# A change to a kernel

A Trainium2 kernel in raw Bass. Each change is traced through the code before it is run; then its result is given, and at the end why.

## The inputs

From the reference program:

~~~python
kernel_name = 'mk_gnn_preln_d4_gnn_r8_953ea3'
~~~

The reference program's inputs, by name, type and shape:

~~~text
x: float32 [12500, 16]
src: int32 [400000]
dst: int32 [400000]
edge_attr_8: float32 [400000, 8]
node_vec1: float32 [12500, 1]
L0_gnn_W1: float32 [16, 96]
L0_gnn_a_src1: float32 [3, 32]
L0_gnn_a_dst1: float32 [3, 32]
L0_gnn_b1: float32 [96]
L0_gnn_W2: float32 [96, 32]
L0_gnn_a_src2: float32 [1, 32]
L0_gnn_a_dst2: float32 [1, 32]
L0_gnn_b2: float32 [32]
L0_gnn_Wf: float32 [32, 16]
L0_gnn_bf: float32 [16]
L1_gnn_W1: float32 [64, 32]
L1_gnn_b1: float32 [64]
L1_gnn_W2: float32 [16, 64]
L1_gnn_b2: float32 [16]
L2_gnn_W_msg_tp: float32 [16, 8, 16]
L2_gnn_W_msg_lin: float32 [16, 16]
L2_gnn_W_upd_tp: float32 [16, 16, 16]
L2_gnn_W_upd_lin: float32 [16, 16]
L3_gnn_pre_w1: float32 [16, 256]
L3_gnn_pre_b1: float32 [256]
L3_gnn_pre_w2: float32 [256, 256]
L3_gnn_pre_b2: float32 [256]
L3_gnn_conv_w: float32 [256, 256]
L3_gnn_conv_b: float32 [256]
L3_gnn_post_w1: float32 [512, 256]
L3_gnn_post_b1: float32 [256]
L3_gnn_post_w2: float32 [256, 16]
L3_gnn_post_b2: float32 [16]
~~~

## The kernel

This version passes the check below. Parts that the changes do not touch are left out, as marked.

~~~python
from contextlib import ExitStack
import concourse.bass as bass
from concourse import mybir
F32 = mybir.dt.float32
I32 = mybir.dt.int32
BF16 = mybir.dt.bfloat16
F16 = mybir.dt.float16
ALU = mybir.AluOpType
ACT = mybir.ActivationFunctionType
AX = mybir.AxisListType
ds = bass.ds
P = 128
# ... lines 13 to 24 left out
HID = 256
# ... lines 26 to 35 left out
def bcast(ap, shape):
    return ap.to_broadcast(shape)
class Chain:
    def __init__(self, eng, sem, base=0):
        self.eng, self.sem, self.base, self.n = eng, sem, base, 0
# ... lines 41 to 57 left out
class Kernel:
# ... lines 59 to 62 left out
    def sb(self, name, shape, dt=F32, ctx=None):
        self.uid += 1
        return (ctx or self.ctx).enter_context(self.nc.sbuf_tensor(f"{name}_{self.uid}", shape, dt))
# ... lines 66 to 68 left out
    def sem(self, name, ctx):
        self.uid += 1
        s = ctx.enter_context(self.nc.semaphore(f"{name}_{self.uid}"))
        if s.num in self.sem_seen:
            self.sem_old.append(s)
        self.sem_seen.add(s.num)
        return s
# ... lines 76 to 86 left out
    def setup(self):
        nc, t = self.nc, self.t
        sb = self.sb
# ... lines 90 to 104 left out
        self.tail = sb("last_rows", [P, HID])
# ... lines 106 to 985 left out
    def layer0(self):
        nc, t = self.nc, self.t
        F2 = 32
        with ExitStack() as c:
# ... lines 990 to 998 left out
            s_w, s_v, s_z = (self.sem(n, c) for n in ("weights_in", "dve_chain", "cleared"))
            row = lambda ap, n, p: bcast(ap.rearrange("(a n) -> a n", a=1), [p, n])
            with self.block() as block:
                @block.sync
                def _(sp):
# ... lines 1004 to 1011 left out
                    for dst, src in loads:
                        sp.dma_start(dst, src).then_inc(s_w, 16)
                    sp.wait_ge(s_w, 16 * len(loads))
# ... lines 1015 to 1062 left out
            s_b = self.sem("biased", c)
            with self.block() as block:
                @block.vector
                def _(v):
                    v.tensor_tensor(S2, S2, bcast(b2[:].unsqueeze(1), [P, NT, F2]), ALU.add).then_inc(s_b, 1)
# ... lines 1068 to 1075 left out
        sb, sem = (lambda n, s, d=F32: self.sb(n, s, d, c)), (lambda n: self.sem(n, c))
# ... lines 1077 to 1115 left out
        sb, sem = (lambda n, s, d=F32: self.sb(n, s, d, c)), (lambda n: self.sem(n, c))
# ... lines 1117 to 1263 left out
    def layer1(self):
# ... lines 1265 to 1267 left out
        with ExitStack() as c:
# ... lines 1269 to 1276 left out
            with ExitStack() as c2:
# ... lines 1278 to 1281 left out
                s_w, s_v, s_z, s_a, s_x = (self.sem(n, c2) for n in ("weights_in", "dve_chain", "cleared", "degree_ready", "root_ready"))
                with self.block() as block:
# ... lines 1284 to 1303 left out
                    def _(sp):
# ... lines 1305 to 1321 left out
                        with nc.allow_non_contiguous_dma(reason="small weights, transposed as they are loaded"):
                            for dst, src in loads:
                                sp.dma_start(dst, src).then_inc(s_w, 16)
                        sp.wait_ge(s_w, 16 * len(loads))
# ... lines 1326 to 1657 left out
    def layer2(self):
# ... lines 1659 to 1661 left out
        with ExitStack() as c:
# ... lines 1663 to 1667 left out
            with ExitStack() as c2:
                T17 = self.sb("T17", [P, NT, W], F32, c2)
                s_w, s_v = (self.sem(n, c2) for n in ("weights_in", "dve_chain"))
# ... lines 1671 to 1673 left out
                with self.block() as block:
                    @block.sync
                    def _(sp):
                        for dst, src in loads:
                            sp.dma_start(dst, src).then_inc(s_w, 16)
                        sp.wait_ge(s_w, 16 * len(loads))
                    @block.vector
                    def _(v):
# ... lines 1682 to 1684 left out
                        v.wait_ge(s_w, 16 * len(loads))
# ... lines 1686 to 1882 left out
                            v.wait_ge(s_vt, k * 2 - 1)
                            v.tensor_tensor(o.E8[:], bcast(self.iota_f[:, 0:8].unsqueeze(1), [P, o.mt, 8]),
                                            bcast(o.H8[:].unsqueeze(2), [P, o.mt, 8]), ALU.is_equal).then_inc(s_vt, 1)
                            v.wait_ge(s_vt, k * 2)
                            self.split(v, w, VT[:], parts)
                        else:
                            v.sem_inc(s_v, 2 * PARTS - 1)
                            w.n += 2 * PARTS - 1
                        self.src_bits(v, w, o, srcc[:, SC:CH], b)
                        for q in range(GR):
                            n = min(4, CH - 4 * q)
                            r = (b + q) % 2
                            if not first(k, 1) or q >= 2:
                                v.wait_ge(s_t, k * GR + (q - 1))
                            v.tensor_tensor(PM[r][:, 0:n], bcast(XF[b][:, 4 * q:4 * q + n, :].unsqueeze(3), [P, n, D, NE_]),
                                            bcast(EA[b][:, 4 * q:4 * q + n, :].unsqueeze(2), [P, n, D, NE_]), ALU.mult).then_inc(s_pm, 1)
                            for g in range(GS):
                                if need[g] == q:
                                    self.equal(v, o, k, b, g)
                            if not first(k, 1):
                                for i in tiles[q]:
                                    if i % ACCS == 0:
                                        self.lane_values(v, o, k - 1, 1 - b, i // ACCS, parts)
                                    self.onehot_dve(v, o, k - 1, 1 - b, i)
                        v.wait_ge(s_pm, k * GR + GR)
                        v.sem_inc(s_used, 1)
                        if first(k, 1):
                            K[0] = w.n
                        assert w.n == K[0]
                    chunks(v, NCH, 3, compute)
                    k, b = NCH - 1, (NCH - 1) % 2
                    v.wait_ge(s_ms, NCH * GR)
                    v.tensor_copy(VT[:], VAL[:, SC:CH, :]).then_inc(s_vt, 1)
                    v.wait_ge(s_vt, NCH * 2 - 1)
                    v.tensor_tensor(o.E8[:], bcast(self.iota_f[:, 0:8].unsqueeze(1), [P, o.mt, 8]),
                                    bcast(o.H8[:].unsqueeze(2), [P, o.mt, 8]), ALU.is_equal).then_inc(s_vt, 1)
                    v.wait_ge(s_vt, NCH * 2)
                    last = Chain(v, s_v, w0.n + NCH * K[0])
                    self.split(v, last, VT[:], parts)
                    for i in range(MT2):
                        if i % ACCS == 0:
                            self.lane_values(v, o, k, b, i // ACCS, parts)
                        self.onehot_dve(v, o, k, b, i)
                    self.keep_sums(v, o, keep, turn)
    def layer3(self):
        nc, t = self.nc, self.t
        with ExitStack() as c:
            sb = lambda n, s: self.sb(n, s, F32, c)
            self.qtab = self.dram("message_table", (NP, HID))
            self.hidden = self.dram("hidden", (NT // 2, P, 2 * 2 * P))
            rows = [self.dram(f"message_rows{h}", (E + 1, HID // 2)) for h in range(2)]
            b = {n: sb(n, [P, 2]) for n in ("pre_b1", "pre_b2", "post_b1")}
            rowb = {"conv_b": sb("conv_b", [1, HID]), "post_b2": sb("post_b2", [1, D])}
            ones = sb("ones", [1, P])
            pw2 = sb("post_w2", [P, 2, D])
            s_w, s_o = self.sem("weights_in", c), self.sem("ones_ready", c)
            halves = lambda ap: ap.rearrange("(k p) m -> p k m", p=P)
            with self.block() as block:
                @block.sync
                def _(sp):
                    loads = [(b[n][:], t[f"L3_gnn_{n}"].rearrange("(m p) -> p m", p=P)) for n in b]
                    loads += [(rowb[n][:], t[f"L3_gnn_{n}"].rearrange("(a n) -> a n", a=1)) for n in rowb]
                    loads.append((pw2[:], halves(t["L3_gnn_post_w2"])))
                    with nc.allow_non_contiguous_dma(reason="small biases, a value per partition"):
                        for dst, src in loads:
                            sp.dma_start(dst, src).then_inc(s_w, 16)
                    sp.wait_ge(s_w, 16 * len(loads))
                @block.vector
                def _(v):
                    v.memset(ones[:], 1.0).then_inc(s_o, 1)
            self.message_table(b, rowb, ones)
            self.message_sums(rows, b, rowb, ones)
            self.output(b, rowb, ones, pw2, rows)
    def message_table(self, b, rowb, ones):
        nc, t = self.nc, self.t
        groups = NT // 2
        with ExitStack() as c:
            sb, sem, ps = (lambda n, s: self.sb(n, s, F32, c)), (lambda n: self.sem(n, c)), (lambda n: self.ps(n, [P, 2, 2 * P], c))
            w1 = sb("pre_w1", [D, HID])
            w2 = sb("pre_w2", [P, 2, HID])
# ... lines 1963 to 1968 stand in the diff
            p0, p1, p2, p3 = (ps(f"ps{i}") for i in range(4))
            s_w, s_s, s_p, s_t, s_h, s_1, s_a1, s_2, s_a2, s_3, s_q = (sem(n) for n in (
                "weights_in", "staged", "pe_passed", "transposed", "hT_copied", "first_ready", "hidden1_ready", "second_ready",
                "hidden2_ready", "conv_ready", "messages_ready"))
            s_sp = sem("sp_passed")
            s_ho = [sem(f"hidden_out{i}") for i in range(2)]
            s_qo = [sem(f"messages_out{i}") for i in range(2)]
            halves = lambda ap: ap.rearrange("(k p) m -> p k m", p=P)
            tabv = self.qtab.rearrange("(p t) w -> p t w", p=P)
            hidv = self.hidden.rearrange("g p x -> p g x")
            with self.block() as block:
                @block.sync
# ... lines 1981 to 1986 stand in the diff
                        sp.sem_inc(s_sp, 1)
                        sp.dma_start(hidv[:, ds(at, 1), :], a2[i][:].rearrange("p m n -> p (m n)").unsqueeze(1)).then_inc(s_ho[i], 16)
                        sp.wait_ge(s_q, n_q)
                        sp.sem_inc(s_sp, 1)
                        sp.dma_start(tabv[:, ds(at2, 2), :], q[i][:]).then_inc(s_qo[i], 16)
                    chunks(sp, groups, 3, store)
                    for i in range(2):
                        n = (groups + 1 - i) // 2
                        sp.wait_ge(s_ho[i], 16 * n)
                        sp.wait_ge(s_qo[i], 16 * n)
                @block.gpsimd
                def _(pool):
                    def stage(g, i):
                        if not first(g, 2):
                            pool.wait_ge(s_t, g - 1)
                        pool.tensor_copy(xs[i][:], self.H[:, ds(g * 2, 2), :]).then_inc(s_s, 1)
# ... lines 2003 to 2009 stand in the diff
                            pe.wait_ge(s_h, g)
                        pe.sem_inc(s_p, 1)
                        for j in range(2):
                            last = pe.transpose(p0[0:D, 0, j * P:(j + 1) * P], xs[i][:, j, :], self.ident[:])
                        last.then_inc(s_t, 1)
                    def one(g):
                        pe.wait_ge(s_h, g + 1)
                        if not first(g, 1):
                            pe.wait_ge(s_a1, 2 * g)
                        for m in range(2):
                            last = pe.matmul(p1[:, m, :], w1[:, m * P:(m + 1) * P], hT[:], start=True, stop=True)
                        last.then_inc(s_1, 1)
                    def product(g, i):
                        more = not (isinstance(g, int) and g == groups - 1)
                        if more:
                            turn(g + 1, 1 - i)
                        pe.wait_ge(s_a1, 2 * g + 2)
                        if not first(g, 1):
                            pe.wait_ge(s_a2, 2 * g)
                        for m in range(2):
                            for k in range(2):
                                last = pe.matmul(p2[:, m, :], w2[:, k, m * P:(m + 1) * P], a1[:, k, :], start=k == 0, stop=k == 1)
                        last.then_inc(s_2, 1)
                        if more:
                            one(g + 1)
                        pe.wait_ge(s_a2, 2 * g + 2)
                        if not first(g, 1):
# ... lines 2037 to 2044 stand in the diff
                    chunks(pe, groups, 2, product, tail=1)
                @block.scalar
                def _(a):
                    def copy(g, i):
                        a.wait_ge(s_t, g + 1)
                        if not first(g, 1):
                            a.wait_ge(s_1, g)
                        nc.scalar.activation(hT[:], p0[0:D, 0, :], ACT.Copy).then_inc(s_h, 1)
                        a.wait_ge(s_1, g + 1)
                        if not first(g, 1):
                            a.wait_ge(s_2, g)
                        for m in range(2):
                            nc.scalar.activation(a1[:, m, :], p1[:, m, :], ACT.Relu, bias=b["pre_b1"][:, m:m + 1]).then_inc(s_a1, 1)
# ... lines 2058 to 2063 stand in the diff
                            v.wait_ge(s_ho[i], (g - i) * 8)
                            v.wait_ge(s_3, g - 1)
                        for m in range(2):
                            v.tensor_scalar(a2[i][:, m, :], p2[:, m, :], b["pre_b2"][:, m:m + 1], None, ALU.add).then_inc(s_a2, 1)
# ... lines 2068 to 2074 stand in the diff
        RING = 4
        count = EP // SUB
        HALF = HID // 2
        PX, HB = 6, 3
        PC = SUB - PX
        HE = HB * P
        FIRST = CODES // 2 + 1
        assert PX == 2 * HB and (count - RING - 1) % RING == 0
        with ExitStack() as c:
            sb, sem = (lambda n, s, d=F32: self.sb(n, s, d, c)), (lambda n: self.sem(n, c))
            IX = [sb(f"src_index{b}", [P, SUB], I32) for b in range(RING)]
            G = [sb(f"gathered{b}", [P, SUB, HID]) for b in range(RING)]
            SM = [sb(f"same{b}", [P, SUB]) for b in range(RING)]
            TB = sb("table_parts", [P, PARTS, CODES, P], BF16)
            CO = sb("code_onehot", [P, CODES, PX * P], BF16)
            CR = [sb(f"code_rows{i}", [P, PX, 2, P], F16) for i in range(2)]
            MK = [sb(f"masked{h}", [P, HE]) for h in range(2)]
            HS = [sb(f"hidden{h}", [P, 2, HE]) for h in range(2)]
            W1R = sb("pre_w1_by_lane", [P, HID])
            w2, wc, WC = (sb(n, [P, 2, HID]) for n in ("pre_w2", "conv_w", "edge_w"))
            brow, bpart, bsel = sb("edge_b", [PARTS, HID]), sb("edge_b_parts", [PARTS, PARTS, HID], BF16), sb("edge_b_rows", [PARTS, 2, HID], BF16)
            one16 = sb("ones_bf", [PARTS, P], BF16)
            cid, cidi = sb("code_of", [P, CODES]), sb("code_of_int", [P, CODES], I32)
            hid, hidi = sb("lane_of", [P, 1]), sb("lane_of_int", [P, 1], I32)
            TF = G[RING - 1][:].rearrange("p c f -> p (c f)")[:, 0:CODES * P].rearrange("p (t x) -> p t x", t=CODES)
            w2T = HS[0][:].rearrange("p k e -> p (k e)")[:, 0:4 * P]
            gp = [self.ps(f"lanes_ps{h}", [P, 512], c) for h in range(2)]
            hp = [self.ps(f"hidden_ps{m}", [P, 512], c) for m in range(2)]
            op = [[self.ps(f"message_ps{h}_{i}", [P, 512], c) for i in range(2)] for h in range(2)]
            s_ix = [sem(f"index_in{b}") for b in range(RING)]
            s_o = [sem(f"rows_out{b}") for b in range(RING)]
            s_g = [self.dsem(f"gathered{b}") for b in range(RING)]
            s_cr = [sem(f"code_rows_in{i}") for i in range(2)]
            s_v, s_done, s_pass, s_sp = sem("dve_chain"), sem("rows_ready"), sem("pool_passed"), sem("sp_passed")
            (s_io, s_tz, s_fo, s_tf, s_tb, s_w, s_wp, s_wk, s_og, s_gp, s_mk, s_hid, s_re, s_out, s_ev) = (sem(x) for x in (
                "iota", "table_cleared", "features_out", "table_in", "table_split", "weights_in", "weights_multiplied", "weights_copied",
                "codes_ready", "lanes_ready", "masked_ready", "hidden_ready", "hidden_copied", "messages_ready", "messages_copied"))
            srcv = self.t["src"].rearrange("(p c) -> p c", p=P)
            outv = [r[0:E, :].rearrange("(p c) w -> p c w", p=P) for r in rows]
            crow = self.code_rows.rearrange("(o c) x -> o c x", o=1)
            feat = self.dram("edge_features", (NP, D))
            halves = lambda ap: ap.rearrange("(k p) m -> p k m", p=P)
            peel = RING
            turn = lambda k, b, per: (k // RING + 1) * per if isinstance(k, int) else k * (per // RING) + (per - b * (per // RING))
            last_k = lambda k: isinstance(k, int) and k == count - 1
            with self.block() as block:
                @block.sync
                def _(sp):
                    def prepare():
                        sp.dma_start(feat.rearrange("(p t) d -> p t d", p=P), self.H[:]).then_inc(s_fo, 16)
                        for dst, src in ((w2[:], halves(t["L3_gnn_pre_w2"])), (wc[:], halves(t["L3_gnn_conv_w"]))):
                            sp.dma_start(dst, src).then_inc(s_w, 16)
                        for h in range(8):
                            sp.dma_start(W1R[h * D:(h + 1) * D, :], t["L3_gnn_pre_w1"]).then_inc(s_w, 16)
                        sp.wait_ge(s_fo, 16)
                        sp.wait_ge(s_tz, 1)
                        for t_ in range(CODES):
                            m = min(P, Q8 - t_ * P)
                            sp.dma_start(TF[0:m, t_, :].rearrange("p (h f) -> p h f", f=D),
                                         feat[t_ * 8 * P:(t_ * P + m) * 8, :].rearrange("(p h) f -> p h f", h=8)).then_inc(s_tf, 16)
                    def load(k, b):
                        at, stored, done = held(sp, k * SUB, turn(k, b, 32) - 32, k - (RING - 2))
                        if not first(k, RING):
                            sp.wait_ge(s_o[b], stored)
                            sp.sem_inc(s_sp, 1)
                            sp.wait_ge(s_done, done)
                            sp.sem_inc(s_sp, 1)
                        elif k == RING - 1:
                            sp.wait_ge(s_tb, 1)
                        sp.dma_start(IX[b][:], srcv[:, ds(at, SUB)]).then_inc(s_ix[b], 16)
                        if first(k, 1):
                            prepare()
                            return
                        at, masked = held(sp, k * SUB + PC, 2 * k - 4)
                        if not first(k, 3):
                            sp.wait_ge(s_mk, masked)
                            sp.sem_inc(s_sp, 1)
                        sp.dma_start(CR[b % 2][:].rearrange("p c a e -> p c (a e)"),
                                     bcast(crow[:, ds(at, PX), :], [P, PX, 2 * P])).then_inc(s_cr[b % 2], 16)
                    chunks(sp, count, peel, load, RING, 1)
# ... lines 2155 to 2166 left out
                def _(v):
# ... lines 2168 to 2187 left out
                    w0(v.tensor_copy(bsel[:], bcast(brow[:].unsqueeze(1), [PARTS, 2, HID])))
# ... lines 2189 to 2229 left out
                def _(pe):
                    pe.wait_ge(s_w, 16 * 10)
# ... lines 2232 to 2235 left out
                    for j in range(2):
                        pe.matmul(op[0][1][0:PARTS, 0:HID], bcast(b1["pre_b2"][:, j:j + 1], [P, PARTS]), wc[:, j, :], start=j == 0, stop=False)
                    pe.matmul(op[0][1][0:PARTS, 0:HID], ones[0:1, 0:PARTS], rowb["conv_b"][:], start=False, stop=True)
                    pe.wait_ge(s_wk, 1)
                    for k in range(2):
                        for j in range(2):
                            last = pe.matmul(op[0][0][:, k * HID:(k + 1) * HID], w2T[:, (2 * j + k) * P:(2 * j + k + 1) * P], wc[:, j, :],
# ... lines 2243 to 2246 left out
                    def pick(k, b):
# ... lines 2248 to 2265 left out
                        for h in range(2):
# ... lines 2267 to 2269 left out
                            for j in range(HB):
                                to = op[h][j // 2][:, j % 2 * HID:(j % 2 + 1) * HID]
                                for m in range(2):
                                    pe.matmul(to, HS[h][:, m, j * P:(j + 1) * P], WC[:, m, :], start=m == 0 and j != 1, stop=False, skip_group_check=True)
                                if j:
                                    n = 2 if j == 1 else 1
                                    last = pe.matmul(op[h][j // 2][:, 0:n * HID], one16[:], bsel[:, 0:n, :], start=False, stop=True,
# ... lines 2277 to 2280 left out
                def _(a):
# ... lines 2282 to 2284 left out
                    nc.scalar.activation(brow[:], op[0][1][0:PARTS, 0:HID], ACT.Copy)
                    nc.scalar.activation(WC[:].rearrange("p k m -> p (k m)"), op[0][0][:], ACT.Copy).then_inc(s_wk, 1)
                    def store(k, b):
                        at = k * SUB if isinstance(k, int) else a.snap(k * SUB)
                        nb = (b + 1) % RING
                        if not last_k(k):
# ... lines 2291 to 2297 left out
                            for h in range(2):
# ... lines 2299 to 2305 left out
                                nc.scalar.activation(G[nb][:, col:col + 2, :], op[h][0][:].rearrange("p (a f) -> p a f", f=HID), ACT.Relu)
                                nc.scalar.activation(G[nb][:, col + 2, :], op[h][1][:, 0:HID], ACT.Relu).then_inc(s_ev, 1)
# ... lines 2308 to 2315 left out
    def output(self, b, rowb, ones, pw2, rows):
        nc, t = self.nc, self.t
        groups = NT // 2
        with ExitStack() as c:
            sb, sem, ps = (lambda n, s, d=F32: self.sb(n, s, d, c)), (lambda n: self.sem(n, c)), (lambda n: self.ps(n, [P, 2, 2 * P], c))
            w1 = sb("post_w1", [P, 4, HID])
            EI = [sb(f"end_index{i}", [P, 2], I32) for i in range(2)]
            AG = [sb(f"sums{i}", [P, 2, HID]) for i in range(2)]
# ... lines 2324 to 2328 left out
            s_w, s_ei, s_t, s_aT, s_1, s_z, s_2, s_th, s_x, s_out, s_p = (sem(n) for n in (
# ... lines 2330 to 2335 left out
            with self.block() as block:
                @block.sync
                def _(sp):
                    sp.dma_start(w1[:], t["L3_gnn_post_w1"].rearrange("(k p) m -> p k m", p=P)).then_inc(s_w, 16)
# ... lines 2340 to 2365 left out
                def _(pe):
                    pe.wait_ge(s_w, 16)
# ... lines 2368 to 2375 left out
                    def product(g, i):
# ... lines 2377 to 2390 left out
                        for j in range(2):
                            for k in range(2):
                                pe.matmul(p2[:, 0, j * D:(j + 1) * D], z[:, k, j * P:(j + 1) * P], pw2[:, k, :], start=k == 0, stop=False)
                            last = pe.matmul(p2[:, 0, j * D:(j + 1) * D], ones[:], rowb["post_b2"][:], start=False, stop=True)
# ... lines 2395 to 2432 left out
_INS = ['x', 'src', 'dst', 'edge_attr_8', 'L0_gnn_W1', 'L0_gnn_a_src1', 'L0_gnn_a_dst1', 'L0_gnn_b1', 'L0_gnn_W2',
        'L0_gnn_a_src2', 'L0_gnn_a_dst2', 'L0_gnn_b2', 'L0_gnn_Wf', 'L0_gnn_bf', 'L1_gnn_W1', 'L1_gnn_b1', 'L1_gnn_W2',
        'L1_gnn_b2', 'L2_gnn_W_msg_tp', 'L2_gnn_W_msg_lin', 'L2_gnn_W_upd_tp', 'L2_gnn_W_upd_lin', 'L3_gnn_pre_w1',
        'L3_gnn_pre_b1', 'L3_gnn_pre_w2', 'L3_gnn_pre_b2', 'L3_gnn_conv_w', 'L3_gnn_conv_b', 'L3_gnn_post_w1',
# ... lines 2437 to 2452 left out
~~~

## The check

Each version is built for the chip and then run in the instruction-level simulator with its race detector on. The run must end, and the outputs must be finite and agree with the reference within bounds. A version can fail by a data race, a semaphore race, a deadlock, NaN or inf, wrong values, a read of memory that it has not written, or a refusal by the build. The simulator fills memory that was never written with NaN and refuses most reads of bytes that still belong to an earlier tile. The race detector takes semaphore waits and drains, with what follows from them, as order. Queue order serves between TensorE's matmuls and transposes, except in the row-tile case below; on another engine it does not order a compute instruction's write after an earlier compute instruction's read, whatever the distance. It also counts as data races, when nothing orders them, two engines on one PSUM bank and 32-partition quadrant, reads included; two matmuls from different row tiles of one tiling mode into one bank and quadrant; and two Pool instructions in which different Q7 cores both read or both write the same 16 partitions, the cores being counted from each operand's start partition. A wait on an engine's compute instruction covers its earlier compute instructions. Most reads of SBUF or PSUM bytes last written under another tensor's name are refused, padding included.

## Change 1, to the kernel above

~~~diff
--- before.py
+++ after.py
@@ -1963,6 +1963,8 @@
             wc = sb("conv_w", [P, 2, HID])
             xs = [sb(f"staged{i}", [P, 2, D]) for i in range(2)]
             hT = sb("hT", [D, 2 * P])
+            cb = sb("conv_b_rows", [P, HID])
+            s_b = sem("bias_added")
             a1 = sb("hidden1", [P, 2, 2 * P])
             a2 = [sb(f"hidden2_{i}", [P, 2, 2 * P]) for i in range(2)]
             q = [sb(f"messages{i}", [P, 2, HID]) for i in range(2)]
@@ -1981,6 +1983,7 @@
                 def _(sp):
                     for dst, src in ((w1[:], t["L3_gnn_pre_w1"]), (w2[:], halves(t["L3_gnn_pre_w2"])), (wc[:], halves(t["L3_gnn_conv_w"]))):
                         sp.dma_start(dst, src).then_inc(s_w, 16)
+                    sp.dma_start(cb[:], bcast(t["L3_gnn_conv_b"].rearrange("(a n) -> a n", a=1), [P, HID])).then_inc(s_w, 16)
                     def store(g, i):
                         at, at2, n_a2, n_q = held(sp, g * 1, g * 2, 2 * g + 2, g + 1)
                         sp.wait_ge(s_a2, n_a2)
@@ -2003,7 +2006,7 @@
                     chunks(pool, groups, 3, stage)
                 @block.tensor
                 def _(pe):
-                    pe.wait_ge(s_w, 48)
+                    pe.wait_ge(s_w, 64)
                     def turn(g, i):
                         pe.wait_ge(s_s, g + 1)
                         if not first(g, 1):
@@ -2037,8 +2040,7 @@
                             pe.wait_ge(s_q, g)
                         for j in range(2):
                             for k in range(2):
-                                pe.matmul(p3[:, j, :], a2[i][:, k, j * P:(j + 1) * P], wc[:, k, :], start=k == 0, stop=False)
-                            last = pe.matmul(p3[:, j, :], ones[:], rowb["conv_b"][:], start=False, stop=True)
+                                last = pe.matmul(p3[:, j, :], a2[i][:, k, j * P:(j + 1) * P], wc[:, k, :], start=k == 0, stop=k == 1)
                         last.then_inc(s_3, 1)
                     turn(0, 0)
                     one(0)
@@ -2058,6 +2060,7 @@
                     chunks(a, groups, 3, copy)
                 @block.vector
                 def _(v):
+                    v.wait_ge(s_w, 64)
                     def evac(g, i):
                         v.wait_ge(s_2, g + 1)
                         if not first(g, 2):
@@ -2068,7 +2071,9 @@
                         v.wait_ge(s_3, g + 1)
                         if not first(g, 2):
                             v.wait_ge(s_qo[i], (g - i) * 8)
-                        v.tensor_scalar(q[i][:], p3[:], 0.0, None, ALU.max).then_inc(s_q, 1)
+                        v.tensor_tensor(q[i][:], p3[:], bcast(cb[:].unsqueeze(1), [P, 2, HID]), ALU.add).then_inc(s_b, 1)
+                        v.wait_ge(s_b, g + 1)
+                        v.tensor_scalar(q[i][:], q[i][:], 0.0, None, ALU.max).then_inc(s_q, 1)
                     chunks(v, groups, 3, evac)
     def message_sums(self, rows, b1, rowb, ones):
         nc, t = self.nc, self.t
~~~

### Trace

**Step 1. The hunks.**
- Allocations: adds `cb` [P, HID] fp32 in SBUF (1 KiB per partition) and semaphore `s_b`, both in the context of `message_table`.
- Sync: adds a fourth DMA, `L3_gnn_conv_b` broadcast to [P, HID] into `cb`, adding 16 to `s_w`.
- PE preamble: `s_w` threshold goes from 48 to 64.
- PE third product: the `ones` x `rowb["conv_b"]` matmul into `p3` goes; `stop` moves to k == 1, and `last` is now the weight matmul.
- DVE preamble: adds `v.wait_ge(s_w, 64)`.
- DVE evacuation: one `tensor_scalar` on `p3` becomes a `tensor_tensor` from `p3` and `cb` to `q[i]`, a wait on `s_b`, and an in-place `tensor_scalar` max on `q[i]`.

**Step 2. Names and shapes.** Is `sem` defined where `s_b = sem("bias_added")` stands? The line `sb, sem, ps = (lambda n, s: ...), (lambda n: self.sem(n, c)), ...` opens the context, above `w1`, so yes. `cb`, `s_b` and the dictionary `b` are three different names. `self.sem` adds a reused number to `sem_old`; what is done with that list is in left-out lines, but `s_b` is created before the block, as are the other semaphores.

**Step 3. The DMA into `cb`.** The source is `bcast(t["L3_gnn_conv_b"].rearrange("(a n) -> a n", a=1), [P, HID])`. The vector has 256 elements, since `rowb["conv_b"]` is a [1, HID] tile loaded from the same tensor. The view is [1, 256], widened to [128, 256] with a partition step of 0 in DRAM and a contiguous last dimension. The destination is all of `cb`, each element named once. The Trainium skill's DMA page lets a source repeat and forbids only a repeated destination. So 128 x 256 elements are written, with no part left unwritten under the name `cb`.

**Step 4. The count on `s_w`.** Three DMAs in the loop give 48 and the fourth gives 64. Could 64 be met while one of them is still landing? Each adds at most 16, so 64 needs every increment of all four. PE at `pe.wait_ge(s_w, 64)` therefore has `w1`, `w2` and `wc`; DVE at its own wait has `cb`. A threshold left at 48 would have been ambiguous, because early parts of the fourth could have filled in, but both printed waits use the total. Sync issues all four before `store`, with no wait ahead of them, so neither waiter can hold them back.

**Step 5. PSUM accumulation in `p3`.** `p3` is [P, 2, 256] fp32, 2 KiB, one bank. For j = 0: k = 0 has start, k = 1 adds and stops. For j = 1: k = 0 has start and clears the bits of the whole bank, but not the data. Does that damage j = 0? Its group is finished and no later matmul adds to columns 0–255; its data stays. The second group then overwrites and adds in columns 256–511. `last` is the j = 1, k = 1 matmul, and `last.then_inc(s_3, 1)` is on the final write. One increment per group, as `v.wait_ge(s_3, g + 1)` expects.

**Step 6. Evacuation, trip g = 0, i = 0.** DVE waits `s_3` >= 1, skips the `s_qo` wait, runs `tensor_tensor(q[0], p3, cb broadcast, ALU.add)`, and `s_b` becomes 1. It waits `s_b` >= 1, then `tensor_scalar(q[0], q[0], 0.0, None, ALU.max)` makes `s_q` 1. The second reads what the first just wrote on the same engine; the skill's VectorE page warns that the drain does not make this safe without a semaphore. `v.wait_ge(s_b, g + 1)` supplies exactly that.

Trip g = 1, i = 1: `s_b` to 2, wait 2, `s_q` to 2, in `q[1]`.

Trip g = 2, i = 0: `(g - i) * 8` = 16 on `s_qo[0]`, so the store from trip 0 has landed before `q[0]` is rewritten. Trip 3 waits 16 on `s_qo[1]`; trip 4 waits 32 on `s_qo[0]`. In the last trip, groups - 1, `s_b` reaches groups and the wait is groups. The expression g + 1 in the loop is the form already used with `s_2` and `s_3`. Only DVE increments `s_b` and only DVE waits on it, one at a time, so no other increment can meet the wait.

**Step 7. Reuse of `p3` by PE.** Before the third product of g, PE has `pe.wait_ge(s_q, g)`. The increment of `s_q` used to come from the reader of `p3`; now it comes from the max, which does not touch PSUM. Does the wait still cover the reader? The max of g - 1 starts after `s_b` >= g, met only by completion of the add of g - 1. For g = 1: `s_q` >= 1 implies the max of 0, which implies the add of 0. The bank is free before PE writes, and the add itself starts only after `s_3` >= g + 1. No two engines are in that bank together.

**Step 8. The store of `q[i]`.** Sync waits `s_q` >= `n_q` = g + 1 before the DMA. The increment is on the max, the last writer of `q[i]`, so neither the unclipped sum nor a half-done pass is read. With `s_q` on the add instead, it would have been a race; the add increments `s_b`.

**Step 9. Operand legality.** The add takes one input from PSUM and one from SBUF, which is within the limit of one PSUM tensor input; its output is SBUF. The only two SBUF operands of the max are its source and destination, identical and not shifted, so the skill's warning on partial overlap in 2-port mode is not met. Everything starts at partition 0, so no quadrants differ. Shapes: `q[i]` [128, 2, 256], `p3` [128, 2, 2P = 256], `cb` widened by a middle step of 0 to [128, 2, 256].

**Step 10. Values.** Old: max(a2·wc + ones·b, 0). New: max((a2·wc) + b, 0), with column f taking `conv_b[f]` for both j. Only fp32 rounding of the last addition can differ.

**Step 11. What the removed matmul leaves.** `rowb` and `ones` become unused in `message_table`, but `message_sums` still reads both. No wait went with the removed line: the `ones` memset lies in an earlier block of `layer3`.

**Step 12. Cycles and space.** Could DVE's initial wait close a cycle? It depends only on the sync DMAs of step 4, which depend on nothing. The wait on `s_b` depends on the preceding DVE instruction alone. `cb` adds 1 KiB to a phase of about 17 KiB of local tiles; the `message_sums` tiles live under the same outer context are far larger, and `cb` is released with `c`.

**Step 13. Weighing.** No fault was found. The riskiest new access is the in-place max on `q[i]` straight after the add, closed by `v.wait_ge(s_b, g + 1)`; next is the reuse of `p3`, closed by `pe.wait_ge(s_q, g)` through that same wait. The forecast is a pass, with residual doubt in the left-out handling of reused semaphores.

Verdict before the run: it passes the check (chance of passing: 95 in 100).

### Result

The version passed the check.

## Why change 1 passed

A near version failed with a semaphore race:

~~~text
SemaphoreRace: PE (I-45885) waits for semaphore $140 weights_in_765 >= 48, which can be met by SP (I-45763) (incremented it to 16), SP (I-45764) (incremented it to 32), SP (I-45765) (incremented it to 48) and also by SP (I-45764) (incremented it to 32), SP (I-45765) (incremented it to 48), SP (I-45766) (incremented it to 64): on hardware the wait may pass after either.
~~~

From that version to this one:

~~~diff
--- before.py
+++ after.py
@@ -2007,5 +2007,5 @@
                 @block.tensor
                 def _(pe):
-                    pe.wait_ge(s_w, 48)
+                    pe.wait_ge(s_w, 64)
                     def turn(g, i):
                         pe.wait_ge(s_s, g + 1)
~~~

Four DMAs now share `s_w`, each adding 16, with no wait between them, so the only value that proves any one of them has landed is the total, 64. The change's `pe.wait_ge(s_w, 64)` uses that total, and so does the new `v.wait_ge(s_w, 64)` before DVE reads `cb`.

The near version kept `pe.wait_ge(s_w, 48)` beside the added `sp.dma_start(cb[:], ...)`. Its message says 48 can be met by the first three SP increments or by the second to fourth. In the second case the first load, `w1` in the order of the loop, may still be in flight when PE multiplies by it. The message supplies the checker's rule. The DMA skill page gives the chip's reason: DMAs finish independently, and when several share one semaphore the increments of one can fill the count of another. A chip run of that version is not run.

The other sensitive place is the two-step evacuation. `v.wait_ge(s_b, g + 1)` orders the in-place max after the add that writes `q[i]`. Through the same wait, `s_q` still implies that the read of `p3` has ended, so `pe.wait_ge(s_q, g)` keeps protecting the bank.

The trace in hindsight. The forecast was right. Step 4 decided it: it counted 64, found both printed waits at the total, and said that 48 would have been ambiguous, which the near version's message confirms. Steps 6 and 7 closed the other real risk, the add and max on `q[i]` and the reuse of `p3`. Recounted: trips 2, 3 and 4 wait for 16, 16 and 32 on `s_qo[i]`, and `s_b` is g + 1 after trip g. Step 2 left open what is done with `sem_old`, on left-out lines; the pass settles that for this check.

To carry over. When a DMA is added to a semaphore that other loads already share, raise to the new total every wait on that semaphore unless the new DMA's increment is ordered after that wait or after the increments that it counts; without such order an old partial total no longer shows which loads have landed.
